# Scatter tiling at 130 columns, deeper operand buffering, and a reordered setup and slot schedule across the engines

A Trainium2 kernel in raw Bass, reviewed for correctness before it was run.

## The reference

~~~python
import numpy as np
import jax
import jax.numpy as jnp
def _softmax(x, axis=-1):
    return jax.nn.softmax(x, axis=axis)
def _gelu(x):
    return jax.nn.gelu(x, approximate=True)
def _silu(x):
    return jax.nn.silu(x)
def _sigmoid(x):
    return jax.nn.sigmoid(x)
def _layernorm(x, axis=-1, eps=1e-05):
    m = jnp.mean(x, axis=axis, keepdims=True)
    v = jnp.var(x, axis=axis, keepdims=True)
    return (x - m) / jnp.sqrt(v + eps)
def _scatter_add(tgt, idx, src, axis=0):
    return tgt.at[idx].add(src)
def _segment_sum(src, seg, n):
    return jax.ops.segment_sum(src, seg, n)
kernel_name = 'mk_rec_standalone_d1_rec_r8_e1a572'
def setup_inputs(seed: int=0):
    np.random.seed(seed)
    _w = jnp.asarray
    def _rec_inputs():
        import jax
        import jax.numpy as jnp
        _rk = jax.random.key(seed)
        r_last_memory = -0.00493535 + 1.00056 * jax.random.normal(jax.random.fold_in(_rk, 1), (2048, 64), jnp.float32)
        r_all_memory = -0.000612844 + 1.00049 * jax.random.normal(jax.random.fold_in(_rk, 2), (2048, 50, 64), jnp.float32)
        r_seq_item = jnp.stack([jax.random.randint(jax.random.fold_in(jax.random.fold_in(_rk, 3), 0), (2048,), 41, 39933, jnp.int32), jax.random.randint(jax.random.fold_in(jax.random.fold_in(_rk, 3), 1), (2048,), 63, 4989, jnp.int32), jax.random.randint(jax.random.fold_in(jax.random.fold_in(_rk, 3), 2), (2048,), 38, 5000, jnp.int32), jax.random.randint(jax.random.fold_in(jax.random.fold_in(_rk, 3), 3), (2048,), 101, 39979, jnp.int32), jax.random.randint(jax.random.fold_in(jax.random.fold_in(_rk, 3), 4), (2048,), 89, 39994, jnp.int32), jax.random.randint(jax.random.fold_in(jax.random.fold_in(_rk, 3), 5), (2048,), 34, 39958, jnp.int32), jax.random.randint(jax.random.fold_in(jax.random.fold_in(_rk, 3), 6), (2048,), 40, 39975, jnp.int32), jax.random.randint(jax.random.fold_in(jax.random.fold_in(_rk, 3), 7), (2048,), 42, 39988, jnp.int32), jax.random.randint(jax.random.fold_in(jax.random.fold_in(_rk, 3), 8), (2048,), 2, 39974, jnp.int32), jax.random.randint(jax.random.fold_in(jax.random.fold_in(_rk, 3), 9), (2048,), 49, 39949, jnp.int32), jax.random.randint(jax.random.fold_in(jax.random.fold_in(_rk, 3), 10), (2048,), 59, 39959, jnp.int32), jax.random.randint(jax.random.fold_in(jax.random.fold_in(_rk, 3), 11), (2048,), 16, 39997, jnp.int32), jax.random.randint(jax.random.fold_in(jax.random.fold_in(_rk, 3), 12), (2048,), 110, 4987, jnp.int32), jax.random.randint(jax.random.fold_in(jax.random.fold_in(_rk, 3), 13), (2048,), 72, 39966, jnp.int32), jax.random.randint(jax.random.fold_in(jax.random.fold_in(_rk, 3), 14), (2048,), 112, 39977, jnp.int32), jax.random.randint(jax.random.fold_in(jax.random.fold_in(_rk, 3), 15), (2048,), 59, 39987, jnp.int32), jax.random.randint(jax.random.fold_in(jax.random.fold_in(_rk, 3), 16), (2048,), 62, 39918, jnp.int32), jax.random.randint(jax.random.fold_in(jax.random.fold_in(_rk, 3), 17), (2048,), 17, 39863, jnp.int32), jax.random.randint(jax.random.fold_in(jax.random.fold_in(_rk, 3), 18), (2048,), 9, 39975, jnp.int32), jax.random.randint(jax.random.fold_in(jax.random.fold_in(_rk, 3), 19), (2048,), 7, 39923, jnp.int32), jax.random.randint(jax.random.fold_in(jax.random.fold_in(_rk, 3), 20), (2048,), 20, 39948, jnp.int32), jax.random.randint(jax.random.fold_in(jax.random.fold_in(_rk, 3), 21), (2048,), 30, 39988, jnp.int32), jax.random.randint(jax.random.fold_in(jax.random.fold_in(_rk, 3), 22), (2048,), 17, 39972, jnp.int32), jax.random.randint(jax.random.fold_in(jax.random.fold_in(_rk, 3), 23), (2048,), 19, 4997, jnp.int32), jax.random.randint(jax.random.fold_in(jax.random.fold_in(_rk, 3), 24), (2048,), 55, 5000, jnp.int32), jax.random.randint(jax.random.fold_in(jax.random.fold_in(_rk, 3), 25), (2048,), 78, 39998, jnp.int32), jax.random.randint(jax.random.fold_in(jax.random.fold_in(_rk, 3), 26), (2048,), 32, 39967, jnp.int32), jax.random.randint(jax.random.fold_in(jax.random.fold_in(_rk, 3), 27), (2048,), 8, 39993, jnp.int32), jax.random.randint(jax.random.fold_in(jax.random.fold_in(_rk, 3), 28), (2048,), 100, 39935, jnp.int32), jax.random.randint(jax.random.fold_in(jax.random.fold_in(_rk, 3), 29), (2048,), 40, 39939, jnp.int32), jax.random.randint(jax.random.fold_in(jax.random.fold_in(_rk, 3), 30), (2048,), 32, 39969, jnp.int32), jax.random.randint(jax.random.fold_in(jax.random.fold_in(_rk, 3), 31), (2048,), 9, 4999, jnp.int32), jax.random.randint(jax.random.fold_in(jax.random.fold_in(_rk, 3), 32), (2048,), 3, 39989, jnp.int32), jax.random.randint(jax.random.fold_in(jax.random.fold_in(_rk, 3), 33), (2048,), 17, 39997, jnp.int32), jax.random.randint(jax.random.fold_in(jax.random.fold_in(_rk, 3), 34), (2048,), 35, 39953, jnp.int32), jax.random.randint(jax.random.fold_in(jax.random.fold_in(_rk, 3), 35), (2048,), 47, 39995, jnp.int32), jax.random.randint(jax.random.fold_in(jax.random.fold_in(_rk, 3), 36), (2048,), 11, 39967, jnp.int32), jax.random.randint(jax.random.fold_in(jax.random.fold_in(_rk, 3), 37), (2048,), 20, 39918, jnp.int32), jax.random.randint(jax.random.fold_in(jax.random.fold_in(_rk, 3), 38), (2048,), 112, 39986, jnp.int32), jax.random.randint(jax.random.fold_in(jax.random.fold_in(_rk, 3), 39), (2048,), 6, 39937, jnp.int32), jax.random.randint(jax.random.fold_in(jax.random.fold_in(_rk, 3), 40), (2048,), 116, 4996, jnp.int32), jax.random.randint(jax.random.fold_in(jax.random.fold_in(_rk, 3), 41), (2048,), 3, 39965, jnp.int32), jax.random.randint(jax.random.fold_in(jax.random.fold_in(_rk, 3), 42), (2048,), 5, 39958, jnp.int32), jax.random.randint(jax.random.fold_in(jax.random.fold_in(_rk, 3), 43), (2048,), 20, 39979, jnp.int32), jax.random.randint(jax.random.fold_in(jax.random.fold_in(_rk, 3), 44), (2048,), 55, 39988, jnp.int32), jax.random.randint(jax.random.fold_in(jax.random.fold_in(_rk, 3), 45), (2048,), 50, 39974, jnp.int32), jax.random.randint(jax.random.fold_in(jax.random.fold_in(_rk, 3), 46), (2048,), 1, 39990, jnp.int32), jax.random.randint(jax.random.fold_in(jax.random.fold_in(_rk, 3), 47), (2048,), 65, 39994, jnp.int32), jax.random.randint(jax.random.fold_in(jax.random.fold_in(_rk, 3), 48), (2048,), 2, 39934, jnp.int32), jax.random.randint(jax.random.fold_in(jax.random.fold_in(_rk, 3), 49), (2048,), 8, 39935, jnp.int32)], axis=1)
        return (r_last_memory, r_all_memory, r_seq_item)
    r_last_memory, r_all_memory, r_seq_item = _rec_inputs()
    def _L0_rec_setup():
        import jax, jax.numpy as jnp
        import numpy as np
        HIDDEN = 64
        SEQ_LEN = 50
        NUM_ITEM = 5000
        BATCH = 1024
        key = jax.random.key(seed)
        ks = jax.random.split(key, 8)
        all_memory = jax.random.normal(ks[0], (BATCH, SEQ_LEN, HIDDEN), dtype=jnp.float32)
        last_memory = jax.random.normal(ks[1], (BATCH, HIDDEN), dtype=jnp.float32)
        seq_item = jax.random.randint(ks[2], (BATCH, SEQ_LEN), 0, NUM_ITEM)
        s = 1.0 / np.sqrt(HIDDEN)
        Wr = jax.random.normal(ks[3], (HIDDEN, HIDDEN), dtype=jnp.float32) * s
        Ur = jax.random.normal(ks[4], (HIDDEN, HIDDEN), dtype=jnp.float32) * s
        Vr_w = jax.random.normal(ks[5], (HIDDEN,), dtype=jnp.float32) * s
        Vr_b = jnp.zeros((), dtype=jnp.float32)
        return {'all_memory': all_memory, 'last_memory': last_memory, 'seq_item': seq_item, 'Wr': Wr, 'Ur': Ur, 'Vr_w': Vr_w, 'Vr_b': Vr_b}
    _L0_rec_all = _L0_rec_setup()
    _L0_rec_in = {k: v for k, v in _L0_rec_all.items() if k in ('Wr', 'Ur', 'Vr_w', 'Vr_b')}
    del _L0_rec_all
    return {'r_last_memory': r_last_memory, 'r_all_memory': r_all_memory, 'r_seq_item': r_seq_item, 'L0_rec_Wr': _L0_rec_in['Wr'], 'L0_rec_Ur': _L0_rec_in['Ur'], 'L0_rec_Vr_w': _L0_rec_in['Vr_w'], 'L0_rec_Vr_b': _L0_rec_in['Vr_b']}
def reference(r_last_memory, r_all_memory, r_seq_item, L0_rec_Wr, L0_rec_Ur, L0_rec_Vr_w, L0_rec_Vr_b):
    import jax
    import jax.numpy as jnp
    def _L0_rec_ref(all_memory, last_memory, seq_item, Wr, Ur, Vr_w, Vr_b):
        import jax, jax.numpy as jnp
        import numpy as np
        HIDDEN = 64
        SEQ_LEN = 50
        NUM_ITEM = 5000
        BATCH = 1024
        a = jnp.einsum('bsh,kh->bsk', all_memory, Ur)
        l = jnp.einsum('bh,kh->bk', last_memory, Wr)
        h = jnp.tanh(a + l[:, None, :])
        scores = jnp.einsum('bsh,h->bs', h, Vr_w) + Vr_b
        probs = jax.nn.softmax(scores, axis=-1)
        B = probs.shape[0]
        out = jnp.zeros((B, NUM_ITEM), dtype=probs.dtype)
        out = out.at[jnp.arange(B)[:, None], seq_item].add(probs)
        return out
    y = _L0_rec_ref(r_all_memory, r_last_memory, r_seq_item, L0_rec_Wr, L0_rec_Ur, L0_rec_Vr_w, L0_rec_Vr_b)
    return y
_drawn_inputs = setup_inputs
def setup_inputs(seed=0):
    import zlib
    import numpy as np
    out = dict(_drawn_inputs(seed))
    spreads = {}
    factors = {}
    for name, (base, spread) in spreads.items():
        noise = np.random.default_rng([zlib.crc32(name.encode()), seed]).standard_normal(out[name].shape)
        drawn = base * np.exp(spread * noise) if base else spread * noise
        out[name] = jnp.asarray(drawn.astype(out[name].dtype))
    for name, factor in factors.items():
        out[name] = (out[name] * factor).astype(out[name].dtype)
    return out
~~~

## The kernel before

This version passed the check below.

~~~python
from contextlib import ExitStack
import concourse.bass as bass
from concourse import mybir
F32 = mybir.dt.float32
BF16 = mybir.dt.bfloat16
I32 = mybir.dt.int32
ALU = mybir.AluOpType
ACT = mybir.ActivationFunctionType
AX = mybir.AxisListType
BATCH, SEQ, HID, ITEMS = 2048, 50, 64, 5000
P = 128
PAIR = 2 * SEQ
SUPERS = BATCH // (2 * P)
CHUNKS = PAIR // 2
GROUPS = -(-CHUNKS // 4)
RUN = 128
MAJORS = ITEMS // RUN
TAIL = ITEMS - MAJORS * RUN
WIDTH = RUN + TAIL
ROWS = 2 * MAJORS
PARTS = 3
BATCH_PAIRS = 8
SLOTS = P // BATCH_PAIRS
UNITS = (3, 3, 2)
NU = len(UNITS)
AB = 4
STAGES = 4
HEAD = 9
HEAD_SLOT = SLOTS - HEAD
X_PIECES = ((0, 4), (4, 8), (8, GROUPS))
STORES = 3
def chunks_of(g):
    return range(4 * g, min(4 * g + 4, CHUNKS))
def group_at(j, slot, lag):
    at = slot - lag
    if -HEAD <= at < GROUPS - HEAD:
        s, g = j + 1, at + HEAD
    elif at >= HEAD_SLOT:
        s, g = j + 2, at - HEAD_SLOT
    else:
        return None
    if isinstance(j, int) and not 0 <= s < SUPERS:
        return None
    return s, g
def number(s, g):
    return GROUPS * s + g
def freed(s, g):
    return number(s, g) - (1 if g else 0)
def wait(eng, sem, value):
    if not isinstance(value, int) or value > 0:
        eng.wait_ge(sem, value)
def steps(eng, last, body):
    with eng.Fori(0, last) as j:
        body(j)
    for j in range(last, SUPERS):
        body(j)
def build(nc, last_memory, all_memory, seq_item, Wr, Ur, Vr_w, Vr_b, out):
    x_dram = all_memory.rearrange("(t p r) s h -> t p (r s h)", p=P, r=2)
    last_dram = last_memory.rearrange("(t p r) h -> p t (r h)", p=P, r=2)
    item_dram = seq_item.rearrange("(t p r) s -> p t (r s)", p=P, r=2)
    out_rows = out.rearrange("(t i g r) n -> t i r g n", i=SLOTS, g=BATCH_PAIRS, r=2)
    with ExitStack() as ctx:
        def sb(name, shape, dt=F32):
            return ctx.enter_context(nc.sbuf_tensor(name, shape, dt))
        def bank(name):
            return ctx.enter_context(nc.psum_tensor(name, [P, 512], F32))
        def sem(name):
            return ctx.enter_context(nc.semaphore(name))
        ident = sb("ident", [P, P])
        w_nat = sb("w_nat", [P, 3, P])
        w_t = sb("w_t", [P, 3, P])
        v_col = sb("v_col", [P, 1])
        v_w = sb("v_w", [P, 4, 32])
        vb_col = sb("vb_col", [P, 1])
        iota_a = sb("iota_a", [P, ROWS], BF16)
        iota_b = sb("iota_b", [P, WIDTH], BF16)
        last_nat = sb("last_nat", [P, SUPERS, P])
        last_t = sb("last_t", [P, SUPERS, P])
        lt = sb("lt", [P, 2, SUPERS, P])
        item = sb("item", [P, SUPERS, PAIR], I32)
        it_f = sb("it_f", [P, SUPERS, PAIR])
        it_neg = sb("it_neg", [P, SUPERS, PAIR])
        it_code = sb("it_code", [P, SUPERS, PAIR])
        it_minor = sb("it_minor", [P, SUPERS, PAIR])
        codes_t = sb("codes_t", [PAIR, SUPERS, 2, P], BF16)
        x = sb("x", [P, PAIR * HID])
        xt = sb("xt", [P, 2, 512])
        z = sb("z", [P, 2, 512])
        h = sb("h", [P, 2, 512])
        s_sb = sb("s_sb", [P, 512])
        sc = sb("sc", [P, PAIR])
        sc_max = sb("sc_max", [P, 2])
        sc_sub = sb("sc_sub", [P, PAIR])
        e = sb("e", [P, PAIR])
        e_sum = sb("e_sum", [P, 2])
        e_inv = sb("e_inv", [P, 2])
        prob = sb("prob", [P, PAIR])
        prob_t = sb("prob_t", [PAIR, P])
        rest1 = sb("rest1", [PAIR, P])
        rest2 = sb("rest2", [PAIR, P])
        ones = sb("ones", [PAIR, P])
        parts = sb("parts", [PAIR, PARTS, P], BF16)
        parts2 = sb("parts2", [PAIR, P, PARTS, 2], BF16)
        codes2 = sb("codes2", [PAIR, 2, P, 2], BF16)
        oh = sb("oh", [PAIR, 2, BATCH_PAIRS, ROWS], BF16)
        a_w = [sb(f"a_w{i}", [PAIR, BATCH_PAIRS, PARTS, ROWS], BF16) for i in range(AB)]
        b_w = [sb(f"b_w{i}", [PAIR, BATCH_PAIRS, WIDTH], BF16) for i in range(AB)]
        stage = [sb(f"stage{i}", [ROWS, BATCH_PAIRS, WIDTH]) for i in range(STAGES)]
        xt_ps = bank("xt_ps")
        a_ps = [bank(f"a_ps{i}") for i in range(2)]
        s_ps = bank("s_ps")
        misc_ps = bank("misc_ps")
        out_ps = [bank(f"out_ps{i}") for i in range(NU)]
        zeroed = sem("zeroed")
        consts = sem("consts")
        w_loaded = sem("w_loaded")
        small_loaded = sem("small_loaded")
        last_loaded = sem("last_loaded")
        item_loaded = sem("item_loaded")
        v_ready = sem("v_ready")
        setup_ps = sem("setup_ps")
        setup_sb = sem("setup_sb")
        item_step = sem("item_step")
        codes_ps = sem("codes_ps")
        codes_sb = sem("codes_sb")
        x_loaded = [sem(f"x_loaded{i}") for i in range(len(X_PIECES))]
        xt_full = sem("xt_full")
        xt_ready = sem("xt_ready")
        a_full = sem("a_full")
        z_ready = sem("z_ready")
        h_ready = sem("h_ready")
        h_used = sem("h_used")
        s_ready = sem("s_ready")
        st_full = sem("st_full")
        softmax_step = sem("softmax_step")
        e_ready = sem("e_ready")
        pt_full = sem("pt_full")
        pt_ready = sem("pt_ready")
        part_step = sem("part_step")
        spread = sem("spread")
        oh_ready = sem("oh_ready")
        ab_ready = sem("ab_ready")
        out_full = sem("out_full")
        out_ready = sem("out_ready")
        stored = [sem(f"stored{i}") for i in range(STAGES)]
        block = ctx.enter_context(nc.Block())
        @block.sync
        def _(sp):
            def load_x(s, piece):
                g0, g1 = X_PIECES[piece]
                lo, hi = 4 * g0 * P, min(4 * g1, CHUNKS) * P
                sp.dma_start(x[:, lo:hi], x_dram[s, :, lo:hi]).then_inc(x_loaded[piece], 16)
            def reload_x(s, piece):
                if isinstance(s, int) and s >= SUPERS:
                    return
                sp.wait_ge(xt_full, number(s - 1, X_PIECES[piece][1]))
                load_x(s, piece)
            def body(j, scatter=True):
                for slot in range(SLOTS):
                    if slot == 4:
                        reload_x(j + 2, 2)
                    if scatter:
                        buf = slot % STAGES
                        sp.wait_ge(out_ready, NU + NU * (SLOTS * j + slot + 1))
                        for r in range(2):
                            rows = out_rows[j, slot, r, :, 0:MAJORS * RUN].rearrange("g (m c) -> m g c", c=RUN)
                            sp.dma_start(rows, stage[buf][MAJORS * r:MAJORS * (r + 1), :, 0:RUN])\
                              .then_inc(stored[buf], 16)
                        sp.dma_start(out_rows[j, slot, :, :, MAJORS * RUN:ITEMS],
                                     stage[buf][MAJORS - 1:ROWS:MAJORS, :, RUN:WIDTH]).then_inc(stored[buf], 16)
                    if slot == HEAD_SLOT + 4:
                        reload_x(j + 3, 0)
                    if slot == HEAD_SLOT + 8:
                        reload_x(j + 3, 1)
            for piece in range(len(X_PIECES)):
                load_x(0, piece)
            reload_x(1, 0)
            reload_x(1, 1)
            body(-1, scatter=False)
            steps(sp, SUPERS - 3, body)
            for buf in range(STAGES):
                sp.wait_ge(stored[buf], 16 * STORES * SUPERS * (SLOTS // STAGES))
        @block.gpsimd
        def _(pool):
            pool.memset(w_nat[:, :, :], 0.0)
            pool.memset(v_w[:, :, :], 0.0).then_inc(zeroed, 1)
            pool.memset(ident[:, :], 0.0).then_inc(consts, 1)
            pool.wait_ge(consts, 1)
            pool.affine_select(out=ident[:, :], in_=ident[:, :], compare_op=ALU.not_equal, fill=1.0, base=0,
                               pattern=[[-1, P]], channel_multiplier=1).then_inc(consts, 1)
            pool.memset(ones[:, :], 1.0)
            pool.iota(iota_a[:, :], pattern=[[1, ROWS]], base=0, channel_multiplier=0,
                      allow_small_or_imprecise_dtypes=True)
            pool.iota(iota_b[:, :], pattern=[[1, WIDTH]], base=0, channel_multiplier=0,
                      allow_small_or_imprecise_dtypes=True).then_inc(consts, 1)
            def body(j):
                s = j + 1
                if isinstance(s, int) and s >= SUPERS:
                    return
                pool.wait_ge(pt_ready, s + 1)
                wait(pool, spread, 2 * s)
                pool.tensor_tensor(parts[:, 0, :], prob_t[:, :], ones[:, :], ALU.mult).then_inc(part_step, 1)
                pool.wait_ge(part_step, 5 * s + 1)
                pool.tensor_tensor(rest1[:, :], prob_t[:, :], parts[:, 0, :], ALU.subtract).then_inc(part_step, 1)
                pool.wait_ge(part_step, 5 * s + 2)
                pool.tensor_tensor(parts[:, 1, :], rest1[:, :], ones[:, :], ALU.mult).then_inc(part_step, 1)
                pool.wait_ge(part_step, 5 * s + 3)
                pool.tensor_tensor(rest2[:, :], rest1[:, :], parts[:, 1, :], ALU.subtract).then_inc(part_step, 1)
                pool.wait_ge(part_step, 5 * s + 4)
                pool.tensor_tensor(parts[:, 2, :], rest2[:, :], ones[:, :], ALU.mult).then_inc(part_step, 1)
            pool.wait_ge(consts, 3)
            body(-1)
            steps(pool, SUPERS - 1, body)
        @block.scalar
        def _(act):
            act.wait_ge(zeroed, 1)
            for r in range(2):
                half = slice(HID * r, HID * (r + 1))
                act.dma_start(w_nat[half, 0, half], Ur).then_inc(w_loaded, 16)
                for item_of_block in range(2):
                    act.dma_start(w_nat[HID * item_of_block:HID * (item_of_block + 1), 1 + r, half], Wr)\
                       .then_inc(w_loaded, 16)
            act.dma_start(last_nat[:, :, :], last_dram).then_inc(last_loaded, 16)
            for r in range(2):
                act.dma_start(v_col[HID * r:HID * (r + 1), :], Vr_w.rearrange("(h a) -> h a", a=1))\
                   .then_inc(small_loaded, 16)
            act.dma_start(vb_col[:, :], Vr_b.rearrange("(b a) -> b a", a=1).to_broadcast((P, 1)))\
               .then_inc(small_loaded, 16)
            act.dma_start(item[:, :, :], item_dram).then_inc(item_loaded, 16)
            act.wait_ge(setup_ps, 1)
            act.activation(w_t[:, :, :], misc_ps[:, 0:3 * P], ACT.Copy).then_inc(setup_sb, 1)
            for half in range(2):
                act.wait_ge(setup_ps, 2 + half)
                act.activation(last_t[:, 4 * half:4 * half + 4, :], a_ps[half][:, :], ACT.Copy).then_inc(setup_sb, 1)
            for k in range(4):
                r, half = k // 2, k % 2
                act.wait_ge(setup_ps, 4 + k)
                act.activation(lt[:, r, 4 * half:4 * half + 4, :], out_ps[k % NU][:, :], ACT.Copy)\
                   .then_inc(setup_sb, 1)
            def body(j, scatter=True, slots=range(SLOTS)):
                s = j + 1
                chain = not isinstance(s, int) or 0 <= s < SUPERS
                for slot in slots:
                    if (at := group_at(j, slot, 0)) is not None:
                        g, n = at[1], len(chunks_of(at[1])) * P
                        act.wait_ge(xt_full, number(*at) + 1)
                        wait(act, a_full, freed(*at))
                        act.activation(xt[:, g % 2, 0:n], xt_ps[:, 0:n], ACT.Copy).then_inc(xt_ready, 1)
                    if chain and slot == 7:
                        act.wait_ge(h_used, number(s, GROUPS))
                        wait(act, st_full, s)
                        act.activation(s_sb[:, :], s_ps[:, :], ACT.Identity, bias=vb_col[:, 0:1]).then_inc(s_ready, 1)
                    if chain and slot == 10:
                        act.wait_ge(softmax_step, 6 * s + 3)
                        act.activation(e[:, :], sc_sub[:, :], ACT.Exp).then_inc(e_ready, 1)
                    if chain and slot == 12:
                        act.wait_ge(pt_full, s + 1)
                        wait(act, part_step, 5 * s)
                        act.activation(prob_t[:, :], misc_ps[0:PAIR, 0:P], ACT.Copy).then_inc(pt_ready, 1)
                    if scatter:
                        buf, at_pair = slot % STAGES, 0
                        act.wait_ge(stored[buf], 16 * STORES * ((SLOTS // STAGES) * j + slot // STAGES))
                        for u, n in enumerate(UNITS):
                            act.wait_ge(out_full, NU * AB + NU * (SLOTS * j + slot) + u + 1)
                            act.activation(stage[buf][:, at_pair:at_pair + n, :], out_ps[u][0:ROWS, 0:n * WIDTH],
                                           ACT.Copy).then_inc(out_ready, 1)
                            at_pair += n
                    if (at := group_at(j, slot, 2)) is not None:
                        g, n = at[1], len(chunks_of(at[1])) * P
                        act.wait_ge(z_ready, number(*at) + 1)
                        wait(act, h_used, freed(*at))
                        act.activation(h[:, g % 2, 0:n], z[:, g % 2, 0:n], ACT.Tanh).then_inc(h_ready, 1)
            body(-2, scatter=False, slots=range(HEAD_SLOT, SLOTS))
            for t in range(SUPERS):
                act.wait_ge(codes_ps, t + 1)
                act.activation(codes_t[:, t, :, :], out_ps[t % NU][0:PAIR, 0:2 * P], ACT.Copy).then_inc(codes_sb, 1)
            act.sem_inc(out_ready, NU)
            body(-1, scatter=False)
            steps(act, SUPERS - 2, body)
        @block.vector
        def _(dve):
            def item_math():
                done = [0]
                def link(ins):
                    done[0] += 1
                    ins.then_inc(item_step, 1)
                    return done[0]
                dve.wait_ge(item_loaded, 16)
                link(dve.tensor_copy(it_f[:, :, :], item[:, :, :]))
                yield
                dve.wait_ge(item_step, done[0])
                link(dve.tensor_scalar(it_neg[:, :, :], it_f[:, :, :], 0.0, float(ITEMS), ALU.is_lt, ALU.mult))
                yield
                dve.wait_ge(item_step, done[0])
                link(dve.tensor_tensor(it_f[:, :, :], it_f[:, :, :], it_neg[:, :, :], ALU.add))
                yield
                dve.wait_ge(item_step, done[0])
                link(dve.tensor_scalar(it_f[:, :, :], it_f[:, :, :], -1.0, float(ITEMS), ALU.max, ALU.min))
                yield
                dve.wait_ge(item_step, done[0])
                link(dve.tensor_scalar(it_neg[:, :, :], it_f[:, :, :], 1.0 / RUN, -(RUN - 1) / (2.0 * RUN),
                                       ALU.mult, ALU.add))
                yield
                dve.wait_ge(item_step, done[0])
                link(dve.tensor_scalar(it_neg[:, :, :], it_neg[:, :, :], ROUND, None, ALU.add))
                yield
                dve.wait_ge(item_step, done[0])
                link(dve.tensor_scalar(it_neg[:, :, :], it_neg[:, :, :], -ROUND, 0.0, ALU.add, ALU.max))
                yield
                dve.wait_ge(item_step, done[0])
                link(dve.tensor_scalar(it_neg[:, :, :], it_neg[:, :, :], float(MAJORS - 1), None, ALU.min))
                yield
                dve.wait_ge(item_step, done[0])
                flat = "p t q -> p (t q)"
                link(dve.scalar_tensor_tensor(it_minor[:, :, :].rearrange(flat), it_neg[:, :, :].rearrange(flat),
                                              -float(RUN), it_f[:, :, :].rearrange(flat), ALU.mult, ALU.add))
                dve.tensor_copy(it_code[:, :, 0:SEQ], it_neg[:, :, 0:SEQ])
                link(dve.tensor_scalar(it_code[:, :, SEQ:PAIR], it_neg[:, :, SEQ:PAIR], float(MAJORS), None,
                                       ALU.add))
                assert done[0] == ITEM_STEPS
                yield
            def add_last(s, g):
                cs = chunks_of(g)
                dve.wait_ge(a_full, number(s, g) + 1)
                wait(dve, h_ready, freed(s, g))
                for r in range(2):
                    own = [c for c in cs if c // (CHUNKS // 2) == r]
                    if not own:
                        continue
                    lo, n = own[0] - cs[0], len(own)
                    view = lambda ap: ap[:, lo * P:(lo + n) * P].rearrange("p (c q) -> p c q", q=P)
                    ins = dve.tensor_tensor(view(z[:, g % 2, :]), view(a_ps[g % 2]),
                                            lt[:, r, s, :].unsqueeze(1).to_broadcast((P, n, P)), ALU.add)
                ins.then_inc(z_ready, 1)
            def softmax_head(s):
                dve.wait_ge(st_full, s + 1)
                wait(dve, softmax_step, 6 * s)
                for t in range(4):
                    for_j = 4 if t < 3 else 1
                    for_c = 4 if t < 3 else 2
                    src = misc_ps[:, :].rearrange("p (c j m) -> p j c m", c=4, j=4)
                    dst = sc[:, 32 * t:32 * t + 8 * for_j if t < 3 else PAIR]
                    ins = dve.tensor_copy(dst.rearrange("p (j c m) -> p j c m", j=for_j, c=for_c),
                                          src[:, 0:for_j, 0:for_c, 2 * t:2 * t + 2])
                ins.then_inc(softmax_step, 1)
                by_row = lambda ap: ap[:, :].rearrange("p (r s) -> p r s", r=2)
                dve.wait_ge(softmax_step, 6 * s + 1)
                dve.tensor_reduce(sc_max[:, :], by_row(sc), AX.X, ALU.max).then_inc(softmax_step, 1)
                dve.wait_ge(softmax_step, 6 * s + 2)
                dve.tensor_tensor(by_row(sc_sub), by_row(sc), sc_max[:, :].unsqueeze(2).to_broadcast((P, 2, SEQ)),
                                  ALU.subtract).then_inc(softmax_step, 1)
            def softmax_tail(s):
                by_row = lambda ap: ap[:, :].rearrange("p (r s) -> p r s", r=2)
                dve.wait_ge(e_ready, s + 1)
                dve.tensor_reduce(e_sum[:, :], by_row(e), AX.X, ALU.add).then_inc(softmax_step, 1)
                dve.wait_ge(softmax_step, 6 * s + 4)
                dve.reciprocal(e_inv[:, :], e_sum[:, :]).then_inc(softmax_step, 1)
                dve.wait_ge(softmax_step, 6 * s + 5)
                wait(dve, pt_full, s)
                dve.tensor_tensor(by_row(prob), by_row(e), e_inv[:, :].unsqueeze(2).to_broadcast((P, 2, SEQ)),
                                  ALU.mult).then_inc(softmax_step, 1)
            def spread_parts(j):
                dve.wait_ge(part_step, 5 * (j + 1))
                wait_own(ab_ready, SLOTS * j)
                dve.tensor_copy(parts2[:, :, :, :],
                                parts[:, :, :].rearrange("k c q -> k q c").unsqueeze(3)
                                .to_broadcast((PAIR, P, PARTS, 2))).then_inc(spread, 1)
                dve.tensor_copy(codes2[:, :, :, :],
                                codes_t[:, j, :, :].unsqueeze(3).to_broadcast((PAIR, 2, P, 2))).then_inc(spread, 1)
                dve.wait_ge(spread, 2 * (j + 1))
            def wait_own(own, value):
                dve.wait_ge(own, value)
            def make_ab(j, i):
                n = SLOTS * j + i
                pairs = slice(BATCH_PAIRS * i, BATCH_PAIRS * (i + 1))
                kg = (PAIR, BATCH_PAIRS)
                dve.wait_ge(out_full, NU * (n + 1))
                two = "k (m a) -> k m a"
                ia = iota_a[0:PAIR, :].rearrange(two, a=2).unsqueeze(1).to_broadcast((*kg, ROWS // 2, 2))
                code = codes2[:, 0, pairs, :].unsqueeze(2).to_broadcast((*kg, ROWS // 2, 2))
                dve.tensor_tensor(oh[:, i % 2, :, :].rearrange("k g (m a) -> k g m a", a=2), ia, code,
                                  ALU.is_equal).then_inc(oh_ready, 1)
                ib = iota_b[0:PAIR, :].rearrange(two, a=2).unsqueeze(1).to_broadcast((*kg, WIDTH // 2, 2))
                minor = codes2[:, 1, pairs, :].unsqueeze(2).to_broadcast((*kg, WIDTH // 2, 2))
                dve.tensor_tensor(b_w[i % AB][:, :, :].rearrange("k g (m a) -> k g m a", a=2), ib, minor,
                                  ALU.is_equal)
                dve.wait_ge(oh_ready, n + 1)
                shape = (*kg, PARTS, ROWS // 2, 2)
                plain = oh[:, i % 2, :, :].rearrange("k g (m a) -> k g m a", a=2).unsqueeze(2).to_broadcast(shape)
                weight = parts2[:, pairs, :, :].unsqueeze(3).to_broadcast(shape)
                dve.tensor_tensor(a_w[i % AB][:, :, :, :].rearrange("k g c (m a) -> k g c m a", a=2), plain, weight,
                                  ALU.mult).then_inc(ab_ready, 1)
            def body(j, scatter=True, slots=range(SLOTS), between=None):
                s = j + 1
                chain = not isinstance(s, int) or 0 <= s < SUPERS
                if scatter:
                    spread_parts(j)
                for slot in slots:
                    if scatter:
                        make_ab(j, slot)
                    if (at := group_at(j, slot, 2)) is not None:
                        add_last(*at)
                    if between is not None:
                        next(between, None)
                    if chain and slot == 9:
                        softmax_head(s)
                    if chain and slot == 11:
                        softmax_tail(s)
            dve.wait_ge(zeroed, 1)
            dve.wait_ge(small_loaded, 48)
            for t in range(4):
                for half in range(2):
                    rows = slice(HID * half, HID * (half + 1))
                    ins = dve.tensor_copy(v_w[rows, t, 2 * t + half:2 * t + half + 1], v_col[rows, 0:1])
            ins.then_inc(v_ready, 1)
            dve.wait_ge(setup_sb, 7)
            math = item_math()
            body(-2, scatter=False, slots=range(HEAD_SLOT, SLOTS), between=math)
            for _ in math:
                pass
            body(-1, scatter=False)
            dve.wait_ge(consts, 3)
            dve.wait_ge(codes_sb, SUPERS)
            steps(dve, SUPERS - 2, body)
        @block.tensor
        def _(pe):
            def transpose(dst, src):
                return pe.transpose(dst, src, ident[0:src.shape[0], 0:src.shape[0]])
            def body(j, scatter=True, slots=range(SLOTS)):
                s = j + 1
                chain = not isinstance(s, int) or 0 <= s < SUPERS
                for slot in slots:
                    if (at := group_at(j, slot, 3)) is not None:
                        g, n = at[1], len(chunks_of(at[1])) * P
                        pe.wait_ge(h_ready, number(*at) + 1)
                        if g == 0:
                            wait(pe, s_ready, at[0])
                        strip = slice(32 * (g % 4), 32 * (g % 4) + 32)
                        pe.matmul(s_ps[strip, 0:n], v_w[:, g // 4, :], h[:, g % 2, 0:n], start=g < 4,
                                  stop=g + 4 >= GROUPS, skip_group_check=True).then_inc(h_used, 1)
                    if (at := group_at(j, slot, 0)) is not None:
                        g = at[1]
                        for piece, (g0, _) in enumerate(X_PIECES):
                            if g == g0:
                                pe.wait_ge(x_loaded[piece], 16 * (at[0] + 1))
                        wait(pe, xt_ready, number(*at))
                        for k, c in enumerate(chunks_of(g)):
                            ins = transpose(xt_ps[:, k * P:(k + 1) * P], x[:, c * P:(c + 1) * P])
                        ins.then_inc(xt_full, 1)
                    if scatter:
                        buf, pair = slot % AB, 0
                        pe.wait_ge(ab_ready, SLOTS * j + slot + 1)
                        for u, n in enumerate(UNITS):
                            pe.wait_ge(out_ready, NU * (SLOTS * j + slot) + u + 1)
                            for q in range(n):
                                for part in range(PARTS):
                                    ins = pe.matmul(out_ps[u][0:ROWS, q * WIDTH:(q + 1) * WIDTH],
                                                    a_w[buf][:, pair, part, :], b_w[buf][:, pair, :],
                                                    start=part == 0, stop=part == PARTS - 1)
                                pair += 1
                            ins.then_inc(out_full, 1)
                    if (at := group_at(j, slot, 0)) is not None:
                        g, n = at[1], len(chunks_of(at[1])) * P
                        pe.wait_ge(xt_ready, number(*at) + 1)
                        wait(pe, z_ready, freed(*at))
                        pe.matmul(a_ps[g % 2][:, 0:n], w_t[:, 0, :], xt[:, g % 2, 0:n], start=True, stop=True)\
                          .then_inc(a_full, 1)
                    if chain and slot == 8:
                        pe.wait_ge(s_ready, s + 1)
                        wait(pe, pt_ready, s)
                        for c in range(4):
                            ins = transpose(misc_ps[:, c * P:(c + 1) * P], s_sb[:, c * P:(c + 1) * P])
                        ins.then_inc(st_full, 1)
                    if chain and slot == 11:
                        pe.wait_ge(softmax_step, 6 * s + 6)
                        transpose(misc_ps[0:PAIR, 0:P], prob[:, :]).then_inc(pt_full, 1)
            pe.wait_ge(consts, 2)
            pe.wait_ge(w_loaded, 6 * 16)
            for k in range(3):
                ins = transpose(misc_ps[:, k * P:(k + 1) * P], w_nat[:, k, :])
            ins.then_inc(setup_ps, 1)
            pe.wait_ge(last_loaded, 16)
            for half in range(2):
                for k in range(4):
                    ins = transpose(a_ps[half][:, k * P:(k + 1) * P], last_nat[:, 4 * half + k, :])
                ins.then_inc(setup_ps, 1)
            for k in range(4):
                r, half = k // 2, k % 2
                pe.wait_ge(setup_sb, 2 + half)
                if k >= NU:
                    pe.wait_ge(setup_sb, 4 + k - NU)
                pe.matmul(out_ps[k % NU][:, :], w_t[:, 1 + r, :], last_t[:, 4 * half:4 * half + 4, :],
                          start=True, stop=True).then_inc(setup_ps, 1)
            pe.wait_ge(v_ready, 1)
            pe.sem_inc(out_full, NU * AB)
            body(-2, scatter=False, slots=range(HEAD_SLOT, SLOTS))
            pe.wait_ge(item_step, ITEM_STEPS)
            pe.wait_ge(setup_sb, 7)
            for t in range(SUPERS):
                if t >= NU:
                    pe.wait_ge(codes_sb, t - NU + 1)
                transpose(out_ps[t % NU][0:PAIR, 0:P], it_code[:, t, :])
                transpose(out_ps[t % NU][0:PAIR, P:2 * P], it_minor[:, t, :]).then_inc(codes_ps, 1)
            body(-1, scatter=False)
            pe.wait_ge(codes_sb, SUPERS)
            steps(pe, SUPERS - 2, body)
ROUND = 1.5 * 2.0 ** 23
ITEM_STEPS = 10
def kernel(**inputs):
    import numpy as np
    import concourse.bacc as bacc
    from concourse.bass_utils import run_bass_kernel_spmd
    nc = bacc.Bacc("TRN2", target_bir_lowering=False, num_devices=1)
    names = ["r_last_memory", "r_all_memory", "r_seq_item", "L0_rec_Wr", "L0_rec_Ur", "L0_rec_Vr_w", "L0_rec_Vr_b"]
    arrays, args = {}, []
    for name in names:
        a = np.ascontiguousarray(inputs[name])
        if a.ndim == 0:
            a = a.reshape(1)
        arrays[name] = a
        args.append(nc.dram_tensor(name, a.shape, mybir.dt.from_np(a.dtype), kind="ExternalInput").ap())
    out = nc.dram_tensor("out", (BATCH, ITEMS), F32, kind="ExternalOutput").ap()
    build(nc, *args, out)
    r = run_bass_kernel_spmd(nc, [arrays], core_ids=[0])
    return r.results[0]["out"]
~~~

## The change

The one-hot scatter now splits each 5000-item row into 38 whole runs of 130 plus a 60-wide tail. This removes the separate tail columns from every matmul, PSUM evacuation and staging buffer. Eight one-hot operand buffers replace four so that the Vector engine can build further ahead. The projection matmul moves one slot later and ahead of the scatter, and the weight spreading for the next super moves to the end of the preceding body. The setup loads move to the sync queue in order of need.

~~~diff
--- before.py
+++ after.py
@@ -12,19 +12,19 @@
 PAIR = 2 * SEQ
 SUPERS = BATCH // (2 * P)
 CHUNKS = PAIR // 2
 GROUPS = -(-CHUNKS // 4)
-RUN = 128
-MAJORS = ITEMS // RUN
-TAIL = ITEMS - MAJORS * RUN
-WIDTH = RUN + TAIL
+RUN = 130
+MAJORS = -(-ITEMS // RUN)
+WHOLE = ITEMS // RUN
+TAIL = ITEMS - WHOLE * RUN
 ROWS = 2 * MAJORS
 PARTS = 3
 BATCH_PAIRS = 8
 SLOTS = P // BATCH_PAIRS
 UNITS = (3, 3, 2)
 NU = len(UNITS)
-AB = 4
+AB = 8
 STAGES = 4
 HEAD = 9
 HEAD_SLOT = SLOTS - HEAD
 X_PIECES = ((0, 4), (4, 8), (8, GROUPS))
@@ -48,10 +48,12 @@
     return number(s, g) - (1 if g else 0)
 def wait(eng, sem, value):
     if not isinstance(value, int) or value > 0:
         eng.wait_ge(sem, value)
-def steps(eng, last, body):
-    with eng.Fori(0, last) as j:
+def steps(eng, last, body, first=0):
+    for j in range(first):
+        body(j)
+    with eng.Fori(first, last) as j:
         body(j)
     for j in range(last, SUPERS):
         body(j)
 def build(nc, last_memory, all_memory, seq_item, Wr, Ur, Vr_w, Vr_b, out):
@@ -72,9 +74,9 @@
         v_col = sb("v_col", [P, 1])
         v_w = sb("v_w", [P, 4, 32])
         vb_col = sb("vb_col", [P, 1])
         iota_a = sb("iota_a", [P, ROWS], BF16)
-        iota_b = sb("iota_b", [P, WIDTH], BF16)
+        iota_b = sb("iota_b", [P, RUN], BF16)
         last_nat = sb("last_nat", [P, SUPERS, P])
         last_t = sb("last_t", [P, SUPERS, P])
         lt = sb("lt", [P, 2, SUPERS, P])
         item = sb("item", [P, SUPERS, PAIR], I32)
@@ -103,10 +105,10 @@
         parts2 = sb("parts2", [PAIR, P, PARTS, 2], BF16)
         codes2 = sb("codes2", [PAIR, 2, P, 2], BF16)
         oh = sb("oh", [PAIR, 2, BATCH_PAIRS, ROWS], BF16)
         a_w = [sb(f"a_w{i}", [PAIR, BATCH_PAIRS, PARTS, ROWS], BF16) for i in range(AB)]
-        b_w = [sb(f"b_w{i}", [PAIR, BATCH_PAIRS, WIDTH], BF16) for i in range(AB)]
-        stage = [sb(f"stage{i}", [ROWS, BATCH_PAIRS, WIDTH]) for i in range(STAGES)]
+        b_w = [sb(f"b_w{i}", [PAIR, BATCH_PAIRS, RUN], BF16) for i in range(AB)]
+        stage = [sb(f"stage{i}", [ROWS, BATCH_PAIRS, RUN]) for i in range(STAGES)]
         xt_ps = bank("xt_ps")
         a_ps = [bank(f"a_ps{i}") for i in range(2)]
         s_ps = bank("s_ps")
         misc_ps = bank("misc_ps")
@@ -162,19 +164,34 @@
                     if scatter:
                         buf = slot % STAGES
                         sp.wait_ge(out_ready, NU + NU * (SLOTS * j + slot + 1))
                         for r in range(2):
-                            rows = out_rows[j, slot, r, :, 0:MAJORS * RUN].rearrange("g (m c) -> m g c", c=RUN)
-                            sp.dma_start(rows, stage[buf][MAJORS * r:MAJORS * (r + 1), :, 0:RUN])\
+                            rows = out_rows[j, slot, r, :, 0:WHOLE * RUN].rearrange("g (m c) -> m g c", c=RUN)
+                            sp.dma_start(rows, stage[buf][MAJORS * r:MAJORS * r + WHOLE, :, :])\
                               .then_inc(stored[buf], 16)
-                        sp.dma_start(out_rows[j, slot, :, :, MAJORS * RUN:ITEMS],
-                                     stage[buf][MAJORS - 1:ROWS:MAJORS, :, RUN:WIDTH]).then_inc(stored[buf], 16)
+                        sp.dma_start(out_rows[j, slot, :, :, WHOLE * RUN:ITEMS],
+                                     stage[buf][WHOLE:ROWS:MAJORS, :, 0:TAIL]).then_inc(stored[buf], 16)
                     if slot == HEAD_SLOT + 4:
                         reload_x(j + 3, 0)
                     if slot == HEAD_SLOT + 8:
                         reload_x(j + 3, 1)
-            for piece in range(len(X_PIECES)):
-                load_x(0, piece)
+            sp.dma_start(last_nat[:, :, :], last_dram).then_inc(last_loaded, 16)
+            sp.wait_ge(zeroed, 1)
+            for r in range(2):
+                half = slice(HID * r, HID * (r + 1))
+                sp.dma_start(w_nat[half, 0, half], Ur).then_inc(w_loaded, 16)
+                for item_of_block in range(2):
+                    sp.dma_start(w_nat[HID * item_of_block:HID * (item_of_block + 1), 1 + r, half], Wr)\
+                      .then_inc(w_loaded, 16)
+            load_x(0, 0)
+            for r in range(2):
+                sp.dma_start(v_col[HID * r:HID * (r + 1), :], Vr_w.rearrange("(h a) -> h a", a=1))\
+                  .then_inc(small_loaded, 16)
+            sp.dma_start(vb_col[:, :], Vr_b.rearrange("(b a) -> b a", a=1).to_broadcast((P, 1)))\
+              .then_inc(small_loaded, 16)
+            load_x(0, 1)
+            sp.dma_start(item[:, :, :], item_dram).then_inc(item_loaded, 16)
+            load_x(0, 2)
             reload_x(1, 0)
             reload_x(1, 1)
             body(-1, scatter=False)
             steps(sp, SUPERS - 3, body)
@@ -190,9 +207,9 @@
                                pattern=[[-1, P]], channel_multiplier=1).then_inc(consts, 1)
             pool.memset(ones[:, :], 1.0)
             pool.iota(iota_a[:, :], pattern=[[1, ROWS]], base=0, channel_multiplier=0,
                       allow_small_or_imprecise_dtypes=True)
-            pool.iota(iota_b[:, :], pattern=[[1, WIDTH]], base=0, channel_multiplier=0,
+            pool.iota(iota_b[:, :], pattern=[[1, RUN]], base=0, channel_multiplier=0,
                       allow_small_or_imprecise_dtypes=True).then_inc(consts, 1)
             def body(j):
                 s = j + 1
                 if isinstance(s, int) and s >= SUPERS:
@@ -212,22 +229,8 @@
             body(-1)
             steps(pool, SUPERS - 1, body)
         @block.scalar
         def _(act):
-            act.wait_ge(zeroed, 1)
-            for r in range(2):
-                half = slice(HID * r, HID * (r + 1))
-                act.dma_start(w_nat[half, 0, half], Ur).then_inc(w_loaded, 16)
-                for item_of_block in range(2):
-                    act.dma_start(w_nat[HID * item_of_block:HID * (item_of_block + 1), 1 + r, half], Wr)\
-                       .then_inc(w_loaded, 16)
-            act.dma_start(last_nat[:, :, :], last_dram).then_inc(last_loaded, 16)
-            for r in range(2):
-                act.dma_start(v_col[HID * r:HID * (r + 1), :], Vr_w.rearrange("(h a) -> h a", a=1))\
-                   .then_inc(small_loaded, 16)
-            act.dma_start(vb_col[:, :], Vr_b.rearrange("(b a) -> b a", a=1).to_broadcast((P, 1)))\
-               .then_inc(small_loaded, 16)
-            act.dma_start(item[:, :, :], item_dram).then_inc(item_loaded, 16)
             act.wait_ge(setup_ps, 1)
             act.activation(w_t[:, :, :], misc_ps[:, 0:3 * P], ACT.Copy).then_inc(setup_sb, 1)
             for half in range(2):
                 act.wait_ge(setup_ps, 2 + half)
@@ -258,12 +261,12 @@
                         wait(act, part_step, 5 * s)
                         act.activation(prob_t[:, :], misc_ps[0:PAIR, 0:P], ACT.Copy).then_inc(pt_ready, 1)
                     if scatter:
                         buf, at_pair = slot % STAGES, 0
-                        act.wait_ge(stored[buf], 16 * STORES * ((SLOTS // STAGES) * j + slot // STAGES))
+                        wait(act, stored[buf], 16 * STORES * ((SLOTS // STAGES) * j + slot // STAGES))
                         for u, n in enumerate(UNITS):
                             act.wait_ge(out_full, NU * AB + NU * (SLOTS * j + slot) + u + 1)
-                            act.activation(stage[buf][:, at_pair:at_pair + n, :], out_ps[u][0:ROWS, 0:n * WIDTH],
+                            act.activation(stage[buf][:, at_pair:at_pair + n, :], out_ps[u][0:ROWS, 0:n * RUN],
                                            ACT.Copy).then_inc(out_ready, 1)
                             at_pair += n
                     if (at := group_at(j, slot, 2)) is not None:
                         g, n = at[1], len(chunks_of(at[1])) * P
@@ -275,9 +278,9 @@
                 act.wait_ge(codes_ps, t + 1)
                 act.activation(codes_t[:, t, :, :], out_ps[t % NU][0:PAIR, 0:2 * P], ACT.Copy).then_inc(codes_sb, 1)
             act.sem_inc(out_ready, NU)
             body(-1, scatter=False)
-            steps(act, SUPERS - 2, body)
+            steps(act, SUPERS - 2, body, first=1)
         @block.vector
         def _(dve):
             def item_math():
                 done = [0]
@@ -294,9 +297,9 @@
                 dve.wait_ge(item_step, done[0])
                 link(dve.tensor_tensor(it_f[:, :, :], it_f[:, :, :], it_neg[:, :, :], ALU.add))
                 yield
                 dve.wait_ge(item_step, done[0])
-                link(dve.tensor_scalar(it_f[:, :, :], it_f[:, :, :], -1.0, float(ITEMS), ALU.max, ALU.min))
+                link(dve.tensor_scalar(it_f[:, :, :], it_f[:, :, :], -1.0, float(MAJORS * RUN), ALU.max, ALU.min))
                 yield
                 dve.wait_ge(item_step, done[0])
                 link(dve.tensor_scalar(it_neg[:, :, :], it_f[:, :, :], 1.0 / RUN, -(RUN - 1) / (2.0 * RUN),
                                        ALU.mult, ALU.add))
@@ -360,17 +363,15 @@
                 dve.tensor_tensor(by_row(prob), by_row(e), e_inv[:, :].unsqueeze(2).to_broadcast((P, 2, SEQ)),
                                   ALU.mult).then_inc(softmax_step, 1)
             def spread_parts(j):
                 dve.wait_ge(part_step, 5 * (j + 1))
-                wait_own(ab_ready, SLOTS * j)
+                wait(dve, ab_ready, SLOTS * j)
                 dve.tensor_copy(parts2[:, :, :, :],
                                 parts[:, :, :].rearrange("k c q -> k q c").unsqueeze(3)
                                 .to_broadcast((PAIR, P, PARTS, 2))).then_inc(spread, 1)
                 dve.tensor_copy(codes2[:, :, :, :],
                                 codes_t[:, j, :, :].unsqueeze(3).to_broadcast((PAIR, 2, P, 2))).then_inc(spread, 1)
                 dve.wait_ge(spread, 2 * (j + 1))
-            def wait_own(own, value):
-                dve.wait_ge(own, value)
             def make_ab(j, i):
                 n = SLOTS * j + i
                 pairs = slice(BATCH_PAIRS * i, BATCH_PAIRS * (i + 1))
                 kg = (PAIR, BATCH_PAIRS)
@@ -379,10 +380,10 @@
                 ia = iota_a[0:PAIR, :].rearrange(two, a=2).unsqueeze(1).to_broadcast((*kg, ROWS // 2, 2))
                 code = codes2[:, 0, pairs, :].unsqueeze(2).to_broadcast((*kg, ROWS // 2, 2))
                 dve.tensor_tensor(oh[:, i % 2, :, :].rearrange("k g (m a) -> k g m a", a=2), ia, code,
                                   ALU.is_equal).then_inc(oh_ready, 1)
-                ib = iota_b[0:PAIR, :].rearrange(two, a=2).unsqueeze(1).to_broadcast((*kg, WIDTH // 2, 2))
-                minor = codes2[:, 1, pairs, :].unsqueeze(2).to_broadcast((*kg, WIDTH // 2, 2))
+                ib = iota_b[0:PAIR, :].rearrange(two, a=2).unsqueeze(1).to_broadcast((*kg, RUN // 2, 2))
+                minor = codes2[:, 1, pairs, :].unsqueeze(2).to_broadcast((*kg, RUN // 2, 2))
                 dve.tensor_tensor(b_w[i % AB][:, :, :].rearrange("k g (m a) -> k g m a", a=2), ib, minor,
                                   ALU.is_equal)
                 dve.wait_ge(oh_ready, n + 1)
                 shape = (*kg, PARTS, ROWS // 2, 2)
@@ -392,10 +393,8 @@
                                   ALU.mult).then_inc(ab_ready, 1)
             def body(j, scatter=True, slots=range(SLOTS), between=None):
                 s = j + 1
                 chain = not isinstance(s, int) or 0 <= s < SUPERS
-                if scatter:
-                    spread_parts(j)
                 for slot in slots:
                     if scatter:
                         make_ab(j, slot)
                     if (at := group_at(j, slot, 2)) is not None:
@@ -405,8 +404,10 @@
                     if chain and slot == 9:
                         softmax_head(s)
                     if chain and slot == 11:
                         softmax_tail(s)
+                    if chain and slot == SLOTS - 1:
+                        spread_parts(s)
             dve.wait_ge(zeroed, 1)
             dve.wait_ge(small_loaded, 48)
             for t in range(4):
                 for half in range(2):
@@ -417,11 +418,11 @@
             math = item_math()
             body(-2, scatter=False, slots=range(HEAD_SLOT, SLOTS), between=math)
             for _ in math:
                 pass
-            body(-1, scatter=False)
             dve.wait_ge(consts, 3)
             dve.wait_ge(codes_sb, SUPERS)
+            body(-1, scatter=False)
             steps(dve, SUPERS - 2, body)
         @block.tensor
         def _(pe):
             def transpose(dst, src):
@@ -446,26 +447,26 @@
                         wait(pe, xt_ready, number(*at))
                         for k, c in enumerate(chunks_of(g)):
                             ins = transpose(xt_ps[:, k * P:(k + 1) * P], x[:, c * P:(c + 1) * P])
                         ins.then_inc(xt_full, 1)
+                    if (at := group_at(j, slot, 1)) is not None:
+                        g, n = at[1], len(chunks_of(at[1])) * P
+                        pe.wait_ge(xt_ready, number(*at) + 1)
+                        wait(pe, z_ready, freed(*at))
+                        pe.matmul(a_ps[g % 2][:, 0:n], w_t[:, 0, :], xt[:, g % 2, 0:n], start=True, stop=True)\
+                          .then_inc(a_full, 1)
                     if scatter:
                         buf, pair = slot % AB, 0
                         pe.wait_ge(ab_ready, SLOTS * j + slot + 1)
                         for u, n in enumerate(UNITS):
                             pe.wait_ge(out_ready, NU * (SLOTS * j + slot) + u + 1)
                             for q in range(n):
                                 for part in range(PARTS):
-                                    ins = pe.matmul(out_ps[u][0:ROWS, q * WIDTH:(q + 1) * WIDTH],
+                                    ins = pe.matmul(out_ps[u][0:ROWS, q * RUN:(q + 1) * RUN],
                                                     a_w[buf][:, pair, part, :], b_w[buf][:, pair, :],
                                                     start=part == 0, stop=part == PARTS - 1)
                                 pair += 1
                             ins.then_inc(out_full, 1)
-                    if (at := group_at(j, slot, 0)) is not None:
-                        g, n = at[1], len(chunks_of(at[1])) * P
-                        pe.wait_ge(xt_ready, number(*at) + 1)
-                        wait(pe, z_ready, freed(*at))
-                        pe.matmul(a_ps[g % 2][:, 0:n], w_t[:, 0, :], xt[:, g % 2, 0:n], start=True, stop=True)\
-                          .then_inc(a_full, 1)
                     if chain and slot == 8:
                         pe.wait_ge(s_ready, s + 1)
                         wait(pe, pt_ready, s)
                         for c in range(4):
~~~

## The check

The check is the build for the chip, then a run in the instruction-level simulator with its race detector on. The run must end, and the outputs must be finite and agree with the reference within bounds. The ways it can end:

A. it passes
B. a data race: two accesses to the same memory (SBUF, PSUM or DRAM) that nothing orders, a PSUM bank conflict among them
C. a semaphore race: a wait that different increments can meet, or an increment or clear that is not ordered with a wait and can change what the wait sees
D. deadlock or hang: instructions wait on each other for ever, whether the build finds the cycle, the simulator stops, or the run times out
E. NaN or inf turns up in an output or on the way
F. wrong values: finite, but they differ from the reference by more than the check allows
G. a read of memory that was never written or still holds another tile's data, or an access out of bounds
H. the build refuses the kernel: no space, an operand or instruction that the hardware rules do not allow, or a check of the builder such as low-precision accumulation
I. the chip stops the program with an error

## The review, before the run

**Operand buffers.** `AB = 8` divides `SLOTS = 16`, so `i % AB` and `slot % AB` name the same buffer.
- `pe.sem_inc(out_full, NU * AB)` seeds 24.
- `make_ab` for slot n waits for 3(n+1) = 24 + 3(n-8+1), which means slot n-8 has been consumed.
- ACT's wait also uses `NU * AB`. The `out_ready` seed of 3 still matches PE's 3n+u+1 and SP's 3+3(n+1).
- All SBUF tensors come to about 154 KB per partition, which fits.

**Projection matmul at lag 1.** Call the group transposed in slot T group n.
- PE in slot T multiplies group n-1. It needs `xt_ready` ≥ n, supplied by ACT in slot T-1, and `z_ready` ≥ n-2, supplied by DVE in slot T-1.
- DVE `add_last(n-2)` in slot T needs `a_full` ≥ n-1, supplied by PE in slot T-1.
- ACT copies group n in slot T after `a_full` ≥ n-1, also supplied by PE in slot T-1.
- Within one slot the dependencies run DVE to PE to ACT, and DVE to ACT, so there is no cycle.
- Groups 12 and 0 share a buffer, and `freed` then demands the full count. Group 12 multiplies in slot 4, is added in slot 5, and leaves `h` in slot 6. Group 0 starts in slot 7.
- The seam holds: `body(-2)` ends lag 1 at g=7, and `body(-1)` slot 0 gives at=-1, g=8.

**parts2 and codes2.** `spread_parts(s)` now runs at the end of body s-1.
- `wait(dve, ab_ready, SLOTS * s)` waits for all 16 builds of that body, so the last readers are done. At s=0 it is correctly skipped.
- `part_step` ≥ 5(s+1) comes from Pool after ACT slot 12, which needs PE slot 11. Nothing that chain needs comes after DVE slot 15.
- Pool's `spread` ≥ 2s guard on `parts` still matches.
- `dve.wait_ge(codes_sb, SUPERS)` now precedes `body(-1)`, so `codes_t` is ready. The codes need only `body(-2)` and the item math, so this cannot block.
- The last call is spread(7) in body 6. Body 7 has `chain` false.

**Setup loads.**
- SP waits `zeroed` before writing `w_nat`. `last_nat` is never memset, so it may load earlier.
- Totals are unchanged: `w_loaded` 96, `small_loaded` 48, one load each for last and item.
- `vb_col` has no direct wait on ACT. It is ordered by DVE's `small_loaded` wait, then `v_ready`, PE and `h_used`.
- `reload_x` still follows all three first loads.

**Stage and stores.**
- ACT waits 48·(4j + slot//4). At j=0 only the first four slots are zero and skipped, and `first=1` makes that value a Python int. The loop then covers 1..5, with 6 and 7 unrolled.
- Stores take partitions 0–37 and 39–76 for columns 0:4940, and partitions 38 and 77 for 4940:5000. Shapes [38,8,130] and [2,8,60] agree with DRAM, and the output is fully covered.

**PSUM.** Three 130-column results take 390 of 512 fp32. Each accumulation group closes before the next `start`. The Trainium skill's PSUM page says that `start` clears bits, not data, so earlier columns survive. ACT reads exactly the columns written.

**Index numerics.**
- For x = 130m+c, the value before rounding is m + (2c-129)/260, at most 0.4962 from m. The margin of 0.0038 far exceeds the fp32 error of about 5e-6.
- Items 5000–5069 fall in row 38 at columns 60–129, which are never stored.
- Larger items clamp to 5070, giving major 38 and minor 130, which matches no iota entry. Dropping them agrees with the reference.
- All codes are at most 130 and exact in bf16. RUN is even, so the `(m a)` view works.

Least trusted is the moved `spread_parts` together with the lag-1 matmul, because both alter cross-engine order. The counts above close both.

A 91%, B 2%, C 1%, D 2%, E 0.5%, F 1.5%, G 0.5%, H 1%, I 0.5%.

Forecast: A

## The result

The version passed the check.

## Why

The version before the change passed and so did this one. No run with a part left out is shown, so the reasons below come from counting in the code.

**Operand ring.** The seed `pe.sem_inc(out_full, NU * AB)` is 24. DVE waits `NU * (n + 1)` before build n, so build 8 needs 27, which is all three units of slot 0. ACT's wait uses the same `NU * AB`. Had ACT kept a seed of 12, it would have read PSUM before the matmul. Eight divides 16, so `i % AB` and `slot % AB` restart in step at each body.

**Projection one slot later.** In PE code order, the matmul under `group_at(j, slot, 1)` follows the transposes and precedes the scatter.
- With n counted from zero over all supers, PE in slot T transposes group n and multiplies group n-1.
- The matmul needs `xt_ready` ≥ n, which ACT gives in slot T-1. The transpose of group n already waits for the same count.
- It needs `z_ready` ≥ n-2 in the usual case, also from slot T-1.
- DVE adds group n-2 in slot T, after the matmul of slot T-1.
- Groups 12 and 0 share a buffer. Group 12 is multiplied in slot 4 and group 0 is copied to `xt` in slot 7. `freed` asks for the full count at `g` of 0. With the usual minus one, that wait would no longer cover group 12.

**Moved `spread_parts`.** It stands after `make_ab` in slot 15 of the body. `wait(dve, ab_ready, SLOTS * j)`, with the body's `s` passed as `j`, asks for all builds through that slot, so nothing still reads `parts2` or `codes2`. The `part_step` it needs comes from Pool, after ACT slot 12 and PE slot 11, all fed by DVE work already issued. If it stood before the last build of a scatter body, DVE would wait on its own later increments and stop. `dve.wait_ge(spread, 2 * (j + 1))` orders the copies before the next build.

**Loads on the sync queue.** `sp.wait_ge(zeroed, 1)` stands before the `w_nat` loads, so the memset cannot race with them. The totals of 96, 48, 16 and 16 match the waits. `vb_col` is covered through DVE's `small_loaded` wait, `v_ready`, PE's matmuls and ACT's `h_used` wait.

**New tiling.** `WHOLE` is 38, `MAJORS` is 39 and `TAIL` is 60.
- The stores cover columns 0:4940 from partitions 0–37 and 39–76, and 4940:5000 from partitions 38 and 77.
- With `MAJORS` left as a floor, items 4940–4999 would have had no row of their own.
- The rounding argument is at most 129/260 = 0.4962 from the integer, so the row is right.
- Items 5000–5069 land in columns 60–129 of the last row. They are never stored, because the tail takes `0:TAIL`.
- Larger items become 5070, with minor 130, which no `iota_b` entry equals.
- Three results of 130 columns use 390 of the 512 in a bank.

**Harmless either way.** `first=1` on ACT takes body 0 out of the loop, where `wait` then drops four waits for zero, which the earlier version made and passed. A clamp left at 5000 would have put large items in column 60 of the last row, which is also not stored.

**Not settled.** The pass does not show how much slack each wait had, nor whether the new order is faster. The slips named above are not run.

## On a chip

The simulator pass leaves open the speed of the new schedule and the behaviour under real DMA timing; nothing shown measures either. For correctness, the waits on DMA semaphores shared by several loads or stores ask for the full total of all those issued up to that point, and by the Trainium skill's page "DMA: Bandwidth & Descriptors" only the full increment means the data has landed.

## The review in hindsight

The forecast was right. The deciding step was to count the lag-1 matmul and the moved `spread_parts` against each engine's program order instead of judging them by their look: "Within one slot the dependencies run DVE to PE to ACT, and DVE to ACT, so there is no cycle", and the wait for "all 16 builds of that body".

The seam check, "`body(-1)` slot 0 gives at=-1, g=8", also mattered, because a lag of one carries a group across two bodies.

One check was left out. `a_ps` first holds the transposes of `last_nat`, and the review does not say what orders ACT's setup reads before the first projection writes there. The code does: earlier in PE order the setup matmuls wait for `setup_sb` of 3, which counts both copies out of `a_ps`, and the first projection also waits for `xt_ready`, which ACT raises after its setup copies. The omission did not affect the forecast.

## What to carry to other kernels

When a pipeline stage moves by one slot, recount each wait as a slot of the engine that raises it. Include the place where a group crosses from one loop body to the next and the place where an odd group count makes neighbours share a buffer.

When a ring of buffers grows, check that every engine uses the same seed and that the ring length divides the slots per body. When a refill moves to the end of a body, check that it follows the last reader in that engine's own code order, that a wait covers that reader's completion, and that nothing it waits for comes later.
